# A change to a kernel

A Trainium2 kernel in raw Bass. Each change is traced through the code before it is run; then its result is given, and at the end why.

## The inputs

The reference program's inputs, by name, type and shape:

~~~text
x: float32 [16, 256, 256]
ctx_512: float32 [16, 256, 128]
L0_attn_Wq: float32 [256, 256]
L0_attn_Wk: float32 [256, 256]
L0_attn_Wv: float32 [256, 256]
L0_attn_lambda_params: float32 [4]
L0_attn_g1: float32 [256]
L0_attn_g2: float32 [16]
L0_attn_g3: float32 [256]
L0_attn_W1: float32 [256, 256]
L0_attn_W2: float32 [256, 256]
L0_xattn_Wq: float32 [256, 256]
L0_xattn_bq: float32 [256]
L0_xattn_Wk: float32 [128, 256]
L0_xattn_bk: float32 [256]
L0_xattn_Wv: float32 [128, 256]
L0_xattn_bv: float32 [256]
L0_ffn_wi: float32 [1024, 256]
L0_ffn_bi: float32 [1024]
L0_ffn_wo: float32 [256, 1024]
L0_ffn_bo: float32 [256]
L0_ffn_lora_A: float32 [8, 16, 256]
L0_ffn_lora_B: float32 [8, 1024, 16]
L0_ffn_gate_w: float32 [8, 256]
L0_ffn_gate_b: float32 [8]
~~~

## The kernel

This version passes the check below. Parts that the changes do not touch are left out, as marked.

~~~python
from contextlib import ExitStack
import numpy as np
import concourse.bass as bass
from concourse import mybir
F32 = mybir.dt.float32
F32R = mybir.dt.float32r
BF16 = mybir.dt.bfloat16
I32 = mybir.dt.int32
ALU = mybir.AluOpType
ACT = mybir.ActivationFunctionType
AX_X = mybir.AxisListType.X
P = 128
UNITS = 16
T = 256
TT = T // P
SU = UNITS // 2
ST = 2 * TT
SW = ST * P
D = 256
KD = D // P
H, HD = 16, 16
GT = P // H
GROUPS = T // GT
TG = 4
SETS = 2
PG = P // (TG * SETS)
ROUNDS = 2
GR = PG // ROUNDS
HT = H * TG
VALUES = KD * SETS * TG
C = 128
FF = 1024
FT = FF // P
EX, R = 8, 16
LN_EPS = 1e-5
RMS_EPS = float(np.finfo(np.float32).eps)
NEWTON = 3
ROOTS = 2 + 3 * NEWTON
FIRST_ROOT = float(0x5F3759DF)
LAMBDA_INIT = 0.8 - 0.6 * float(np.exp(-0.3 * (1 - 1)))
HEAD_SCALE = 1.0 / float(np.sqrt(D // 2))
SLOT_FULL = 16 * (UNITS // 2)
SLOT_FULL_QK = 16 * 4 * (UNITS // 4)
SLOT_FULL_V = 16 * VALUES * (UNITS // 4)
class Unit:
    def __init__(self, pair, offset, least):
        self.pair, self.offset = pair, offset
        self.index = 2 * pair + offset
        self.slot = offset % 2
        self.turn = pair + offset // 2
        self.least = least
    def has(self, back):
        return self.least >= back
    def later(self, n, units):
        return self.index + n < units
def nth(u, per_unit, k, loops=0):
    return u.index * per_unit + (k + loops * UNITS * per_unit)
def landed(u, dmas=1, loops=0):
    return u.turn * (16 * dmas) + 16 * dmas + loops * SLOT_FULL * dmas
def over_units(eng, units, stages, first=0):
    last = max(lag for lag, _ in stages)
    deepest = 4 if last <= 2 and first <= 4 else 6
    assert last + 2 <= deepest and units % 2 == 0
    def step(t, pair=None):
        for lag, emit in stages:
            if pair is not None:
                emit(Unit(pair, t - lag, deepest - lag))
            elif 0 <= t - lag < units:
                emit(Unit(0, t - lag, t - lag))
    for t in range(first, deepest):
        step(t)
    with eng.Fori(deepest // 2, units // 2) as pair:
        for t in range(2):
            step(t, pair)
    for t in range(units, units + last):
        step(t)
def go(n, *emits):
    for emit in emits:
        emit(Unit(0, n, n))
def over_all(units, stages, first, steps):
    for t in range(first, steps):
        for lag, emit in stages:
            if 0 <= t - lag < units:
                emit(Unit(0, t - lag, t - lag))
def decoder(nc, x, ctx_512, Wq, Wk, Wv, lam, g1, g2, g3, W1, W2,
            xWq, xbq, xWk, xbk, xWv, xbv, wi, bi, wo, bo, lora_A, lora_B, gate_w, gate_b, out):
    assert x.shape == (UNITS, T, D)
    with ExitStack() as ctx:
        names = set()
        def sb(name, shape, dt=F32, where=ctx):
            return where.enter_context(nc.sbuf_tensor(name, shape, dt))
        def sem(name):
            assert name not in names
            names.add(name)
            return ctx.enter_context(nc.semaphore(name))
        pairs = [ctx.enter_context(nc.psum_tensor(f"banks{i}", [P, 2, 512], F32)) for i in range(4)]
        bank = [pairs[i // 2][:, i % 2] for i in range(8)]
        def pair(name, shape, where=ctx):
            return [sb(name + "_hi", shape, F32R, where), sb(name + "_lo", shape, F32R, where)]
# ... lines 100 to 129 left out
        w_d = nc.dram_tensor("attn_scratch", (UNITS, T, D), F32).ap()
        x1_d = nc.dram_tensor("x1_scratch", (UNITS, T, D), F32).ap()
        def tiles(dram):
            return dram.rearrange("u (i p) f -> u p i f", p=P)
# ... lines 134 to 136 left out
        MIX = 21720
        LATE = 10240
        LAST_RAW = 30704
        SPREAD = 13200
        PROJECT = 21720
        def below(name, words, where):
            if words:
                sb("below_" + name, [P, words], F32, where)
# ... lines 145 to 225 left out
        with ExitStack() as a:
# ... lines 227 to 230 left out
            m_aT = [pair(f"m_aT{i}", [P, KD, T], a) for i in range(2)]
            m_g = sb("m_g", [P, 512], F32, a)
            m_hT = [pair(f"m_hT{i}", [P, KD, T], a) for i in range(2)]
            m_y = sb("m_y", [P, 2, TT, D], F32, a)
            brow = sb("brow", [P, D], F32, a)
# ... lines 236 to 240 left out
        m_turned, m_hi, m_lo = sem("m_turned"), sem("m_hi"), sem("m_lo")
        m_h, m_gelu, m_ghi, m_glo = sem("m_h"), sem("m_gelu"), sem("m_ghi"), sem("m_glo")
        m_o, m_yd = sem("m_o"), sem("m_yd")
        with ExitStack() as a:
# ... lines 245 to 318 left out
        def blocks(key, rows, k):
            return [nat[key][:, m, k * P:(k + 1) * P] for m in rows]
# ... lines 321 to 327 left out
        EARLY = len(jobs)
        QKV = 2 * KD
# ... lines 330 to 358 left out
        N_QKV, N_EARLY, N_SMALL, N_LATE, N_ROWS = 3, 5, 4, 2, 4
        f_chain = sem("f_chain")
        s_passed = sem("waits_passed")
        def apart(eng):
            eng.sem_inc(s_passed, 1)
        QB = (6, 7, 6, 6)
        VB = (7, 3)
        XB = (7, 2)
        TB = (0, 1, 0, 1)
        TURNED, HIDDEN, MIXED = 6, 7, 2
        LAST = len(jobs) - 4
        def job_bank(n):
            if n < QKV:
                return bank[(n + 2) % 4]
            return bank[n % 2 if n < LAST else 3 - 2 * (n % 2)]
        BIAS = 3
        SHARED = 5
        FILLED, WHOLE = 5, 10
        def flat_x(ap):
            return ap[:, :, :, :].rearrange("p a i (b n) -> p (a i b) n", n=P)
        def flat(ap):
            return ap.rearrange("p a b -> p (a b)")
        def but_first_two(emit):
            return lambda u: None if isinstance(u.index, int) and u.index < 2 else emit(u)
# ... lines 383 to 385 left out
            def load_x(h):
                def emit(u):
                    if h == 0 and u.has(2):
                        sp.wait_ge(p_norm, nth(u, 1, -1))
                        apart(sp)
                    sp.dma_start(xin[:, u.slot, TT * h:TT * h + TT], x_s[u.index][:, TT * h:TT * h + TT]).then_inc(p_in[u.slot], 16)
                return emit
# ... lines 393 to 468 left out
            def load_mx(u):
                if u.has(2):
                    sp.wait_ge(m_xad, nth(u, 1, -1))
                apart(sp)
                sp.dma_start(m_x[:, u.slot], x_t[u.index]).then_inc(m_xin[u.slot], 16)
            def store_x1(u):
                sp.wait_ge(m_yd, nth(u, 1, 1))
                apart(sp)
                sp.dma_start(x1_t[u.index], m_y[:, u.slot]).then_inc(kept[u.slot], 16)
# ... lines 478 to 500 left out
            def load_second(first):
                for e in range(first, first + 2):
                    sp.dma_start(nat["lb"][:, :, e, :], lora_B[e].rearrange("(m p) r -> p m r", p=P)).then_inc(s_w["lb"], 16)
            def load_bias(u):
                sp.dma_start(borow[:, :], bo.rearrange("(a n) -> a n", a=1).broadcast_to([P, D])).then_inc(s_w["rows"], 16)
# ... lines 506 to 564 left out
            def store_out(u):
                sp.wait_ge(f_yd, nth(u, 2, 2))
                apart(sp)
                sp.dma_start(out_t[u.index], f_xb[:, u.slot]).then_inc(stored[u.slot], 16)
# ... lines 569 to 572 left out
        def product(pe, acc, left, right, first=True, last=True, skip=False):
            for n, (a, b) in enumerate(((1, 0), (0, 1), (0, 0))):
                ins = pe.matmul(acc, left(a), right(b), start=first and n == 0, stop=last and n == 2,
                                skip_group_check=skip)
            return ins
        @block.tensor
        def _(pe):
# ... lines 580 to 619 left out
            def turn(dst, tile):
                for k in range(KD):
                    for i in range(TT):
                        ins = pe.transpose(dst[:, k * T + i * P:k * T + (i + 1) * P],
                                           tile[:, i, k * P:(k + 1) * P], identf[:, :])
                return ins
# ... lines 626 to 743 left out
            def mixed(u):
                pe.wait_ge(m_glo, nth(u, 1, 1))
                if u.has(1):
                    pe.wait_ge(m_yd, nth(u, 1, 0))
# ... lines 748 to 752 left out
                for i in range(TT):
                    for k in range(KD):
                        ins = product(pe, mixed_bank[:, i * D:(i + 1) * D],
                                      lambda p: m_hT[u.slot][p][:, k, i * P:(i + 1) * P],
                                      lambda p: w2T[p][:, k, :], k == 0, k == KD - 1)
                ins.then_inc(m_o, 1)
# ... lines 759 to 765 left out
            def turn_cx(u):
                pe.wait_ge(c_norm, nth(u, 1, 1))
                pe.wait_ge(c_clo, nth(u, 1, 1))
                turn(bank[4], c_xn).then_inc(c_turned, 1)
# ... lines 770 to 776 left out
            def queries(u):
                pe.wait_ge(c_lo, nth(u, 1, 1))
                for k in range(KD):
                    ins = product(pe, bank[4][:, 0:T], lambda p: mT[p][:, k, :],
                                  lambda p: c_xT[p][:, k, :], k == 0, k == KD - 1)
                ins.then_inc(c_u, 1)
# ... lines 783 to 792 left out
            def turn_p(u):
                pe.wait_ge(c_pd, nth(u, 2, 2))
                turn(bank[5], c_p).then_inc(c_pturned, 1)
# ... lines 796 to 806 left out
            def crossed(u):
                pe.wait_ge(c_olo, nth(u, 1, 1))
                for i in range(TT):
                    ins = product(pe, bank[5][:, i * D:(i + 1) * D],
                                  lambda p: c_oT[p][:, i * P:(i + 1) * P], lambda p: xwv[p][:, :])
                ins.then_inc(c_f, 1)
            def turn_f(u):
                pe.wait_ge(f_norm, nth(u, 1, 1))
                if u.has(1):
                    pe.wait_ge(f_adm, nth(u, 3, -1))
                turn(bank[0], f_xn).then_inc(f_turned, 1)
# ... lines 818 to 843 left out
            HB = (6, 3, 2, 3)
# ... lines 845 to 1006 left out
        def _(act):
# ... lines 1008 to 1010 left out
            def high_parts(first, last):
                for n in range(first, last):
                    blks, dst, at, k = jobs[n]
                    act.wait_ge(s_turn, n + 1)
                    act.activation(target(dst[0], at), from_bank(job_bank(n), blks, at), ACT.Copy,
                                   scale=g1c[:, k:k + 1] if k is not None else 1.0).then_inc(s_whi, 1)
            def copy_fold():
                act.wait_ge(s_fold, 1)
                act.activation(flat(xqT[:, :, :]), bank[4][:, :], ACT.Copy).then_inc(s_foldc, 1)
                act.activation(flat(xkT[:, :, :]), bank[5][:, 0:2 * C], ACT.Copy).then_inc(s_foldc, 1)
            def lambda_exp():
                act.wait_ge(s_lam, 1)
                act.activation(lexp[:, :], lprod[:, :], ACT.Exp).then_inc(s_lamexp, 1)
# ... lines 1024 to 1030 left out
            def p_split(k):
                def emit(u):
                    if k == 0 and u.has(1):
                        act.wait_ge(p_qkd, nth(u, 4, 0))
                        act.wait_ge(p_vd, nth(u, KD, 0))
                    act.wait_ge(p_turned, nth(u, KD, k + 1))
                    act.activation(p_xT[0][:, k, :], bank[XB[k]][:, :], ACT.Copy).then_inc(p_hi, 1)
                return emit
# ... lines 1039 to 1078 left out
            def m_split(u):
                act.wait_ge(m_turned, nth(u, 1, 1))
                if u.has(2):
                    act.wait_ge(m_h, nth(u, 1, -1))
                act.activation(flat(m_aT[u.slot][0][:, :, :]), bank[TURNED][:, :], ACT.Copy).then_inc(m_hi, 1)
            def m_gelus(u):
                act.wait_ge(m_h, nth(u, 1, 1))
                if u.has(1):
                    act.wait_ge(m_glo, nth(u, 1, 0))
                else:
                    act.wait_ge(p_fin, 4 * SU)
                act.activation(m_g[:, :], bank[HIDDEN][:, :], ACT.Gelu).then_inc(m_gelu, 1)
                act.wait_ge(m_gelu, nth(u, 1, 1))
                if u.has(2):
                    act.wait_ge(m_o, nth(u, 1, -1))
                act.activation(flat(m_hT[u.slot][0][:, :, :]), m_g[:, :], ACT.Copy).then_inc(m_ghi, 1)
            def normalised(u, nmrd, mean_rstd, rstd, src, dst, done):
                act.wait_ge(nmrd, nth(u, 1, 1))
                for i in range(TT):
                    ins = act.activation(dst[:, i], src[:, i], ACT.Identity, bias=mean_rstd[:, i:i + 1], scale=rstd[:, i:i + 1])
                ins.then_inc(done, 1)
            def c_normalise(u):
                if u.has(1):
                    act.wait_ge(c_turned, nth(u, 1, 0))
                    act.wait_ge(c_rrd, nth(u, 1, 0))
                normalised(u, c_nmrd, c_nm, c_rs, c_x[:, u.slot], c_xn, c_norm)
            def c_context(u):
                act.wait_ge(c_cturned, nth(u, 1, 1))
                if u.has(1):
                    act.wait_ge(c_s, nth(u, 1, 0))
                act.activation(c_cT[0][:, :], bank[4][:, 0:T], ACT.Copy).then_inc(c_chi, 1)
            def c_queries(u):
                act.wait_ge(c_u, nth(u, 1, 1))
                if u.has(1):
                    act.wait_ge(c_s, nth(u, 1, 0))
                act.activation(c_uT[0][:, :], bank[4][:, 0:T], ACT.Identity, bias=bqk[:, 0:1]).then_inc(c_uhi, 1)
            def c_split(u):
                act.wait_ge(c_turned, nth(u, 1, 1))
                if u.has(1):
                    act.wait_ge(c_u, nth(u, 1, 0))
                act.activation(flat(c_xT[0][:, :, :]), bank[4][:, :], ACT.Copy).then_inc(c_hi, 1)
# ... lines 1120 to 1127 left out
            def c_psplit(u):
                act.wait_ge(c_pturned, nth(u, 1, 1))
                if u.has(1):
                    act.wait_ge(c_o, nth(u, 1, 0))
                act.activation(flat(c_pT[0][:, :, :]), bank[5][:, :], ACT.Copy).then_inc(c_phi, 1)
            def c_osplit(u):
                act.wait_ge(c_o, nth(u, 1, 1))
                if u.has(1):
                    act.wait_ge(c_f, nth(u, 1, 0))
                act.activation(c_oT[0][:, :], bank[0][:, 0:T], ACT.Copy).then_inc(c_ohi, 1)
            def f_normalise(u):
                if u.has(1):
                    act.wait_ge(f_turned, nth(u, 1, 0))
                normalised(u, f_nmrd, f_nm, f_rs, c_y[:, u.slot], f_xn, f_norm)
            def f_split(u):
                act.wait_ge(f_turned, nth(u, 1, 1))
                if u.has(2):
                    act.wait_ge(f_base, nth(u, 4, -4))
                act.activation(flat(f_xT[u.slot][0][:, :, :]), bank[0][:, :], ACT.Copy).then_inc(f_hi, 1)
            def f_adapters(u):
                act.wait_ge(f_la, nth(u, 1, 1))
                if u.has(1):
                    act.wait_ge(f_adm, nth(u, 3, -1))
                act.activation(f_a[:, :], bank[1][:, T:2 * T], ACT.Copy).then_inc(f_ad_, 1)
            def f_exps(u):
                act.wait_ge(f_top1, nth(u, 1, 1))
                if u.has(1):
                    act.wait_ge(f_md, nth(u, 2, 0))
                act.activation(flat(f_ex[:, :, :]), flat(f_sh[:, :, :]), ACT.Exp).then_inc(f_exd, 1)
            def f_adhigh(u):
                act.wait_ge(f_adm, nth(u, 3, 3))
                if u.has(2):
                    act.wait_ge(f_more, nth(u, 4, -4))
                act.activation(flat(f_adT[u.slot][0][:, :, :]), flat(f_ad[:, :, :]), ACT.Copy).then_inc(f_adhi, 1)
            HB = (6, 3, 2, 3)
# ... lines 1163 to 1182 left out
            def bias_copied():
                act.wait_ge(s_brow, 1)
                act.activation(brow[:, :], bank[BIAS][:, 0:D], ACT.Copy).then_inc(s_browd, 1)
            def head_squares(u):
                act.wait_ge(h_wnd, nth(u, 4, 4))
                act.activation(flat(h_wT[:, u.slot, 0:H // 2, :]), flat(h_wn[:, u.slot]), ACT.Square).then_inc(h_sqd, 1)
# ... lines 1189 to 1319 left out
        def _(dve):
            dve.memset(mhalf[:, :], -0.5).then_inc(s_half, 1)
            dve.memset(onesw[:, :], 1.0).then_inc(s_small, 1)
            def low_parts(first, last):
                for n in range(first, last):
                    blks, dst, at, k = jobs[n]
                    dve.wait_ge(s_whi, n + 1)
                    turned, hi = from_bank(job_bank(n), blks, at), target(dst[0], at).bitcast(F32)
                    if k is None:
                        dve.tensor_tensor(target(dst[1], at), turned, hi, ALU.subtract).then_inc(s_wlo, 1)
                    else:
                        lo = target(dst[1], at)
                        parts = [(lo[:, c], turned[:, c], hi[:, c]) for c in range(4 if at[0] == "heads" else 2)]
                        for to, src, high in parts:
                            ins = dve.scalar_tensor_tensor(out=to, in0=src, scalar=g1c[:, k:k + 1], in1=high,
                                                           op0=ALU.mult, op1=ALU.subtract)
                        ins.then_inc(s_wlo, 1)
            def moments(u, stats, src, st, mv, done):
                for i in range(TT):
                    ins = dve.bn_stats(st[:, i, :], src[:, i, :])
                ins.then_inc(stats, 1)
                dve.wait_ge(stats, nth(u, 1, 1))
                apart(dve)
                for i in range(TT):
                    ins = dve.bn_aggr(mv[:, i, :], st[:, i, :])
                ins.then_inc(done, 1)
            def low(u, hi_done, hi, lo, src, done):
                dve.wait_ge(hi_done, nth(u, 1, 1))
                dve.tensor_tensor(lo, src, hi.bitcast(F32), ALU.subtract).then_inc(done, 1)
            def p_moments(u):
                dve.wait_ge(p_in[u.slot], landed(u, 2))
                for i in range(ST):
                    ins = dve.bn_stats(p_st[:, i, :], xin[:, u.slot, i, :])
                ins.then_inc(p_stats, 1)
                if u.has(1):
                    dve.wait_ge(p_rstd, nth(u, 1, 0))
                    dve.wait_ge(p_norm, nth(u, 1, 0))
                dve.wait_ge(p_stats, nth(u, 1, 1))
                apart(dve)
                for i in range(ST):
                    ins = dve.bn_aggr(p_mv[:, i, :], p_st[:, i, :])
                ins.then_inc(p_var, 1)
            def p_normalise(u):
                if u.has(1):
                    dve.wait_ge(p_turned, nth(u, KD, 0))
                dve.wait_ge(p_rstd, nth(u, 1, 1))
                for i in range(ST):
                    ins = dve.tensor_scalar(p_xn[:, i, :], xin[:, u.slot, i, :], p_mv[:, i, 0:1],
                                            p_rs[:, i:i + 1], ALU.subtract, ALU.mult)
                ins.then_inc(p_norm, 1)
            def p_low(k):
                def emit(u):
                    dve.wait_ge(p_hi, nth(u, KD, k + 1))
                    dve.tensor_tensor(p_xT[1][:, k, :], bank[XB[k]][:, :], p_xT[0][:, k, :].bitcast(F32),
                                      ALU.subtract).then_inc(p_lo, 1)
                return emit
            def p_elus(c):
                def emit(u):
                    dve.wait_ge(p_expd, nth(u, 4, c + 1))
                    dve.scalar_tensor_tensor(out=p_exp[:, c % 2], in0=bank[QB[c]][:, :], scalar=0.0,
                                             in1=p_exp[:, c % 2], op0=ALU.max, op1=ALU.add).then_inc(p_elud, 1)
                return emit
            def make_masks():
                dve.wait_ge(s_const, 1)
                dve.tensor_reduce(tokmask[:, :], identf[:, :].rearrange("p (j t) -> p t j", t=TG), AX_X, ALU.add).then_inc(s_mask, 1)
                dve.tensor_reduce(elow[:, :], identf[:, 0:P // 2], AX_X, ALU.add).then_inc(s_mask, 1)
                dve.wait_ge(s_mask, 2)
                dve.tensor_copy(blockmask[:, :].rearrange("p (n t) -> p n t", t=TG),
                                tokmask[:, :].rearrange("p (o t) -> p o t", o=1).broadcast_to([P, 512 // TG, TG]))
                dve.tensor_scalar(ehigh[:, :], elow[:, :], -1.0, 1.0, ALU.mult, ALU.add).then_inc(s_mask, 1)
            def make_small():
                dve.wait_ge(s_w["small"], 16 * N_SMALL)
                dve.tensor_tensor(lprod[:, :], lamt[:, 0:4:2], lamt[:, 1:4:2], ALU.mult).then_inc(s_lam, 1)
                dve.wait_ge(s_small, 1)
                for k in range(2):
                    ins = dve.tensor_scalar(bkwide[:, k, :], onesw[:, :], bkc[:, k:k + 1], None, ALU.mult)
                ins.then_inc(s_small, 1)
                dve.tensor_scalar(g2row[:, :], g2raw[:, :], 1.0 - LAMBDA_INIT, None, ALU.mult)
            def make_headfac():
                dve.wait_ge(s_lamexp, 1)
                dve.tensor_tensor(ldiff[:, :], lexp[:, 1:2], lexp[:, 0:1], ALU.subtract).then_inc(s_lam, 1)
                dve.wait_ge(s_lam, 2)
                dve.tensor_scalar(qfac[:, :], ldiff[:, :], LAMBDA_INIT, HEAD_SCALE, ALU.subtract, ALU.mult).then_inc(s_mask, 1)
                dve.wait_ge(s_mask, 4)
                dve.tensor_tensor(ehigh[:, :], ehigh[:, :], qfac[:, :], ALU.mult).then_inc(s_mask, 1)
                dve.wait_ge(s_mask, 5)
                dve.scalar_tensor_tensor(out=headfac[:, :], in0=elow[:, :], scalar=HEAD_SCALE, in1=ehigh[:, :],
                                         op0=ALU.mult, op1=ALU.add).then_inc(s_foldlo, 1)
            def low_fold():
                dve.wait_ge(s_folde, 5)
                dve.tensor_tensor(flat(mT[1][:, :, :]), bank[4][:, 0:2 * C], flat(mT[0][:, :, :]).bitcast(F32),
                                  ALU.subtract).then_inc(s_foldlo, 1)
                dve.tensor_tensor(xwv[1][:, :], nat["xv"][:, 0, :], xwv[0][:, :].bitcast(F32), ALU.subtract).then_inc(s_foldlo, 1)
                dve.wait_ge(s_foldlo, 3)
                for b in (4, 5):
                    ins = dve.memset(bank[b][:, :], 0.0)
                ins.then_inc(h_zeroed, 1)
            def head_masked(r, s):
                def emit(u):
                    if s == 0:
                        dve.wait_ge(h_sd, nth(u, ROUNDS, r + 1))
                        if u.has(1):
                            dve.wait_ge(h_ed, nth(u, ROUNDS, r + 1 - ROUNDS))
                    dve.tensor_tensor(h_sm[:, r, 2 * s:2 * s + 2], pairs[s][:, :, :],
                                      blockmask[:, :].rearrange("p (o n) -> p o n", o=1).broadcast_to([P, 2, 512]),
                                      ALU.mult).then_inc(h_smd, 1)
                return emit
            def m_low(u):
                low(u, m_hi, flat(m_aT[u.slot][0][:, :, :]), flat(m_aT[u.slot][1][:, :, :]), bank[TURNED][:, :], m_lo)
            def m_gsplit(u):
                hi, lo = (flat(m_hT[u.slot][p][:, :, :]) for p in range(2))
                dve.wait_ge(m_ghi, nth(u, 1, 1))
                dve.tensor_tensor(lo, m_g[:, :], hi.bitcast(F32), ALU.subtract).then_inc(m_glo, 1)
            def m_residual(u):
                dve.wait_ge(m_o, nth(u, 1, 1))
                dve.wait_ge(m_xad, nth(u, 1, 1))
                if u.has(2):
                    dve.wait_ge(kept[u.slot], u.turn * 16)
                dve.tensor_tensor(flat(m_y[:, u.slot]), bank[TURNED if u.index < SHARED else MIXED][:, :], flat(m_xa[:, u.slot]), ALU.add).then_inc(m_yd, 1)
            def spread_bias():
                dve.wait_ge(s_w["rows"], 16 * N_ROWS)
                dve.tensor_copy(bwide[0][:, :, :], bic[:, :].rearrange("p (f o) -> p f o", o=1).broadcast_to([P, FT, P])).then_inc(s_bwide, 1)
                dve.wait_ge(s_bwide, 1)
                dve.tensor_tensor(bwide[1][:, :, :], bic[:, :].rearrange("p (f o) -> p f o", o=1).broadcast_to([P, FT, P]),
                                  bwide[0][:, :, :].bitcast(F32), ALU.subtract).then_inc(s_bwide, 1)
            def clear_gate():
                for k in range(2):
                    dve.wait_ge(h_qkin[1][k], SLOT_FULL_QK)
                dve.memset(nat["gw"][:, 0, :], 0.0).then_inc(s_half, 1)
            def gate_beside():
                dve.wait_ge(s_wlo, LAST + 2)
                dve.tensor_copy(gwT[0][:, :, EX:2 * EX], gwT[1][:, :, 0:EX].bitcast(F32)).then_inc(f_beside, 1)
            def c_moments(u):
                dve.wait_ge(c_xin[u.slot], landed(u))
                if u.has(1):
                    dve.wait_ge(c_nmrd, nth(u, 1, 0))
                moments(u, c_stats, c_x[:, u.slot], c_st, c_mv, c_var)
            def c_low(u):
                low(u, c_hi, flat(c_xT[0][:, :, :]), flat(c_xT[1][:, :, :]), bank[4][:, :], c_lo)
            def c_clow(u):
                low(u, c_chi, c_cT[0][:, :], c_cT[1][:, :], bank[4][:, 0:T], c_clo)
            def c_usplit(u):
                dve.wait_ge(c_uhi, nth(u, 1, 1))
                dve.scalar_tensor_tensor(out=c_uT[1][:, :], in0=bank[4][:, 0:T], scalar=bqk[:, 0:1],
                                         in1=c_uT[0][:, :].bitcast(F32), op0=ALU.add,
                                         op1=ALU.subtract).then_inc(c_ulo, 1)
            def c_constant(u):
                dve.wait_ge(c_rrd, nth(u, 1, 1))
                dve.tensor_reduce(c_r[:, :], c_rr[:, :, :], AX_X, ALU.add).then_inc(c_rd, 1)
            def c_max(u):
                dve.wait_ge(c_s, nth(u, 1, 1))
                dve.tensor_reduce(c_mx[:, :], bank[5][:, :].rearrange("p (i k) -> p i k", i=TT),
                                  AX_X, ALU.max).then_inc(c_mxd, 1)
                dve.wait_ge(c_mxd, nth(u, 1, 1))
                dve.wait_ge(c_rd, nth(u, 1, 1))
                dve.scalar_tensor_tensor(out=c_mr[:, :], in0=c_r[:, :], scalar=bqbk[:, 0:1], in1=c_mx[:, :],
                                         op0=ALU.add, op1=ALU.add).then_inc(c_mrd, 1)
                dve.wait_ge(c_mrd, nth(u, 1, 1))
                if u.has(1):
                    dve.wait_ge(c_pd, nth(u, 2, 0))
                dve.scalar_tensor_tensor(out=c_nb[:, :], in0=c_r[:, :], scalar=bqbk[:, 0:1], in1=c_mr[:, :],
                                         op0=ALU.add, op1=ALU.subtract).then_inc(c_nbd, 1)
            def c_plow(u):
                dve.wait_ge(c_pd, nth(u, 2, 2))
                if u.has(1):
                    dve.wait_ge(c_yd, nth(u, 2, 0))
                dve.reciprocal(c_inv[:, :], c_sum[:, :]).then_inc(c_invd, 1)
                low(u, c_phi, flat(c_pT[0][:, :, :]), flat(c_pT[1][:, :, :]), bank[5][:, :], c_plo)
            def c_olow(u):
                low(u, c_ohi, c_oT[0][:, :], c_oT[1][:, :], bank[0][:, 0:T], c_olo)
            def c_residual(u):
                dve.wait_ge(c_f, nth(u, 1, 1))
                dve.wait_ge(c_xbd, nth(u, 1, 1))
                dve.wait_ge(c_invd, nth(u, 1, 1))
                if u.has(2):
                    dve.wait_ge(f_xbd, nth(u, 1, -1))
                    dve.wait_ge(f_norm, nth(u, 1, -1))
                for i in range(TT):
                    dve.scalar_tensor_tensor(out=c_y[:, u.slot, i], in0=bank[5][:, i * D:(i + 1) * D],
                                             scalar=c_inv[:, i:i + 1], in1=c_x[:, u.slot, i],
                                             op0=ALU.mult, op1=ALU.add).then_inc(c_yd, 1)
            def f_moments(u):
                dve.wait_ge(c_yd, nth(u, 2, 2))
                if u.has(1):
                    dve.wait_ge(f_nmrd, nth(u, 1, 0))
                moments(u, f_stats, c_y[:, u.slot], f_st, f_mv, f_var)
            def f_low(u):
                low(u, f_hi, flat(f_xT[u.slot][0][:, :, :]), flat(f_xT[u.slot][1][:, :, :]), bank[0][:, :], f_lo)
            chain = {"n": 0, "sem": f_chain}
            LINKS = 11
            def link(u, ins):
                chain["n"] += 1
                ins.then_inc(chain["sem"], 1)
                dve.wait_ge(chain["sem"], nth(u, LINKS, chain["n"]))
            def f_shift(u):
                chain["n"] = 0
                dve.wait_ge(f_lg1, nth(u, 1, 1))
                dve.wait_ge(f_ad_, nth(u, 1, 1))
                both = bank[1][:, 0:TT * 2 * EX].rearrange("p (i e) -> p i e", i=TT)
                link(u, dve.tensor_tensor(f_lg[:, :, :], both[:, :, EX:2 * EX],
                                          gbrow[:, :].rearrange("p (o e) -> p o e", o=1).broadcast_to([P, TT, EX]), ALU.add))
                link(u, dve.tensor_tensor(f_lg[:, :, :], f_lg[:, :, :], both[:, :, 0:EX], ALU.add))
                link(u, dve.tensor_reduce(f_mx[:, :], f_lg[:, :, :], AX_X, ALU.max))
                dve.tensor_tensor(f_sh[:, :, :], f_lg[:, :, :],
                                  f_mx[:, :].rearrange("p (i o) -> p i o", o=1).broadcast_to([P, TT, EX]),
                                  ALU.subtract).then_inc(f_top1, 1)
            def f_rank(u):
                dve.wait_ge(f_exd, nth(u, 1, 1))
                link(u, dve.tensor_reduce(f_sm[:, :], f_ex[:, :, :], AX_X, ALU.add))
                link(u, dve.reciprocal(f_iv[:, :], f_sm[:, :]))
                ins = dve.tensor_tensor(f_sc[:, :, :], f_ex[:, :, :],
# ... lines 1531 to 1564 left out
            def f_masked(u):
# ... lines 1566 to 1572 left out
                dve.wait_ge(f_adm, nth(u, 3, 2))
                dve.tensor_tensor(f_ad[:, 1], f_ad[:, 1], f_ad[:, 0], ALU.subtract).then_inc(f_adm, 1)
            def f_adlow(u):
                hi, lo = (flat(f_adT[u.slot][p][:, :, :]) for p in range(2))
                dve.wait_ge(f_adhi, nth(u, 1, 1))
                dve.tensor_tensor(lo, flat(f_ad[:, :, :]), hi.bitcast(F32), ALU.subtract).then_inc(f_adlo, 1)
            HB = (6, 3, 2, 3)
            def total(j):
                def emit(u):
                    dve.wait_ge(f_more, nth(u, 4, j + 1))
                    dve.wait_ge(f_h1d, nth(u, 4, j + 1))
                    if j >= 2 or u.has(1):
                        dve.wait_ge(f_hlo, nth(u, 4, j - 1))
                    for c in range(2):
                        f = 2 * j + c
                        ins = dve.scalar_tensor_tensor(out=f_hs[:, j % 2, c * T:(c + 1) * T], in0=bank[HB[j]][:, c * T:(c + 1) * T],
                                                       scalar=nbic[:, f:f + 1], in1=f_h1[:, j % 2, c * T:(c + 1) * T],
                                                       op0=ALU.max, op1=ALU.add)
                    ins.then_inc(f_hsd, 1)
                return emit
            def f_residual(u):
                dve.wait_ge(f_fed, nth(u, 4, 4))
                dve.wait_ge(f_xbd, nth(u, 1, 1))
                for i in range(TT):
                    dve.scalar_tensor_tensor(out=f_xb[:, u.slot, i], in0=bank[7][:, i * D:(i + 1) * D],
                                             scalar=f_vs[:, u.slot, i:i + 1], in1=f_xb[:, u.slot, i],
                                             op0=ALU.mult, op1=ALU.add).then_inc(f_yd, 1)
            def bias_made(u):
                if not isinstance(u.index, int) or u.index:
                    return
                dve.wait_ge(s_w["rows"], 16 * (N_ROWS + 1))
                dve.wait_ge(s_browd, 1)
                dve.scalar_tensor_tensor(out=borow[:, :], in0=borow[:, :], scalar=2.0, in1=brow[:, :],
                                         op0=ALU.mult, op1=ALU.add).then_inc(s_borow, 1)
                dve.wait_ge(s_borow, 1)
                dve.tensor_scalar(nbic[:, :], bic[:, :], -1.0, None, ALU.mult).then_inc(s_borow, 1)
                dve.wait_ge(s_borow, 2)
            def head_sums(u):
                dve.wait_ge(h_sqd, nth(u, 1, 1))
                if u.has(1):
                    dve.wait_ge(h_rhd, nth(u, ROOTS, 0))
                dve.tensor_reduce(h_ss[:, :], flat(h_wT[:, u.slot, 0:H // 2, :]).rearrange("p (n e) -> p n e", e=HD),
                                  AX_X, ALU.add).then_inc(h_ssd, 1)
            def head_newton(u):
                def step(ins, k):
                    ins.then_inc(h_rhd, 1)
                    dve.wait_ge(h_rhd, nth(u, ROOTS, k))
                dve.wait_ge(h_ssd, nth(u, 1, 1))
                if u.has(1):
                    dve.wait_ge(h_n1d, nth(u, 1, 0))
                step(dve.tensor_scalar(h_ms[:, :], h_ss[:, :], 1.0 / HD, RMS_EPS, ALU.mult, ALU.add), 1)
                step(dve.tensor_scalar(h_rh[:, :].bitcast(I32), h_ms[:, :].bitcast(I32), -0.5, FIRST_ROOT, ALU.mult, ALU.add), 2)
                for n in range(NEWTON):
                    step(dve.scalar_tensor_tensor(out=h_ss[:, :], in0=h_rh[:, :], scalar=-0.5, in1=h_ms[:, :],
                                                  op0=ALU.mult, op1=ALU.mult), 3 * n + 3)
                    step(dve.tensor_tensor(h_ss[:, :], h_ss[:, :], h_rh[:, :], ALU.mult), 3 * n + 4)
                    step(dve.scalar_tensor_tensor(out=h_rh[:, :], in0=h_ss[:, :], scalar=1.5, in1=h_rh[:, :],
                                                  op0=ALU.add, op1=ALU.mult), 3 * n + 5)
            def head_normal(u):
                rows = flat(h_wn[:, u.slot]).rearrange("p (n e) -> p n e", e=HD)
                dve.tensor_tensor(rows, rows, h_rh[:, :].rearrange("p (n o) -> p n o", o=1).broadcast_to([P, ST * H, HD]),
                                  ALU.mult).then_inc(h_n1d, 1)
            def head_gain(u):
                dve.wait_ge(h_n1d, nth(u, 1, 1))
                rows = flat(h_wn[:, u.slot]).rearrange("p (n e) -> p n e", e=HD)
                dve.tensor_tensor(rows, rows, g2row[:, :].rearrange("p (o e) -> p o e", o=1).broadcast_to([P, ST * H, HD]),
                                  ALU.mult).then_inc(h_atd, 1)
            def head_added(u):
                dve.wait_ge(h_t3d, nth(u, 1, 1))
                rows = flat(h_wn[:, u.slot])
                dve.tensor_tensor(rows, rows, flat(h_t3[:, :, :]), ALU.mult).then_inc(h_a2d, 1)
            go(0, p_moments, p_normalise)
            low_parts(0, 2)
            go(0, p_low(0), p_low(1))
            low_parts(2, QKV)
            make_small()
            make_masks()
            make_headfac()
            go(1, p_moments)
            go(0, p_elus(0))
            go(1, p_normalise)
            low_parts(QKV, EARLY)
            go(0, p_elus(1), p_elus(2), p_elus(3))
            low_parts(EARLY, EARLY + 2)
            go(1, p_low(0), p_low(1))
            go(2, p_moments)
            low_parts(EARLY + 2, EARLY + 4)
            go(1, p_elus(0))
            go(2, p_normalise)
            go(1, p_elus(1))
            low_parts(EARLY + 4, EARLY + 6)
            go(1, p_elus(2))
            low_parts(EARLY + 6, EARLY + 8)
            low_fold()
            go(0, head_masked(0, 0), head_masked(0, 1))
            go(3, p_moments)
            go(1, p_elus(3))
            go(2, p_low(0), p_low(1), p_elus(0))
            go(0, head_masked(1, 0), head_masked(1, 1))
            go(3, p_normalise)
            go(2, p_elus(1), p_elus(2))
            go(1, head_masked(0, 0))
            over_all(SU, [(4, head_masked(0, 1)), (1, p_moments), (6, head_newton), (3, p_elus(3)), (2, p_low(0)),
                          (2, p_low(1)), (6, head_normal), (6, head_gain), (5, head_sums), (2, p_elus(0)),
                          (4, head_masked(1, 0)), (4, head_masked(1, 1)), (1, p_normalise), (2, p_elus(1)),
                          (2, p_elus(2)), (3, head_masked(0, 0)), (6, head_added)], FILLED, WHOLE)
            go(6, head_masked(0, 1))
            go(4, head_newton)
            go(7, p_elus(3))
            go(4, head_normal, head_gain)
            go(0, m_low)
            go(1, m_low)
            go(0, m_gsplit)
            go(6, head_masked(1, 0), head_masked(1, 1))
            go(2, m_low)
            go(4, head_added)
            go(1, m_gsplit)
            go(7, head_masked(0, 0), head_masked(0, 1))
            clear_gate()
            go(0, m_residual)
            go(5, head_sums, head_newton)
            go(3, m_low)
            go(2, m_gsplit)
            go(5, head_normal)
            go(1, m_residual)
            go(5, head_gain)
            go(0, c_moments)
            go(4, m_low)
            go(6, head_sums)
            go(7, head_masked(1, 0), head_masked(1, 1))
            go(2, m_residual)
            go(3, m_gsplit)
            go(6, head_newton)
            go(5, m_low, head_added)
            go(4, m_gsplit)
            go(3, m_residual)
            go(6, head_normal)
            go(0, c_clow)
            go(6, m_low, head_gain)
            go(0, c_constant)
            go(4, m_residual)
            go(5, m_gsplit)
            go(1, c_moments)
            go(7, m_low)
            go(0, c_low)
            go(5, m_residual)
            go(7, head_sums)
            go(6, m_gsplit)
            go(7, head_newton)
            go(8, m_low)
            go(6, m_residual)
            go(7, m_gsplit)
            go(6, head_added)
            go(9, m_low)
            go(7, head_normal, m_residual)
            go(8, m_gsplit)
            go(7, head_gain)
            go(0, c_usplit)
            go(10, m_low)
            go(8, m_residual)
            go(0, c_max)
            go(1, c_clow)
            go(9, m_gsplit)
            go(11, m_low)
            go(7, head_added)
            spread_bias()
            go(9, m_residual)
            go(10, m_gsplit)
            go(12, m_low)
            go(0, c_plow)
            go(1, c_low)
            go(10, m_residual)
            go(11, m_gsplit)
            low_parts(LAST, LAST + 1)
            go(13, m_low)
            go(12, m_gsplit)
            low_parts(LAST + 1, LAST + 2)
            gate_beside()
            go(11, m_residual)
            go(0, c_olow, c_residual)
            low_parts(LAST + 2, LAST + 3)
            go(14, m_low)
            go(12, m_residual)
            low_parts(LAST + 3, LAST + 4)
            go(13, m_gsplit)
            go(15, m_low)
            go(13, m_residual)
            go(14, m_gsplit, m_residual)
            go(15, m_gsplit, m_residual)
            over_units(dve, UNITS, [(2, f_moments), (4, total(2)), (1, c_usplit), (4, total(3)), (1, c_constant), (3, f_masked),
                                    (1, c_max), (3, f_adlow), (0, c_moments), (2, f_low), (3, f_gate), (0, c_clow), (1, c_plow),
                                    (3, total(0)), (3, total(1)), (1, c_olow), (2, f_shift), (0, c_low), (1, c_residual),
                                    (2, f_rank), (2, bias_made), (4, f_residual)], 2)
        @block.gpsimd
        def _(pool):
            pool.memset(identf[:, :], 0.0).then_inc(s_cleared, 1)
            pool.memset(tril[:, :, :], 1.0).then_inc(s_cleared, 1)
            pool.wait_ge(s_cleared, 2)
            pool.affine_select(out=identf[:, :], in_=identf[:, :], compare_op=ALU.not_equal, fill=1.0, base=0,
                               pattern=[[-1, P]], channel_multiplier=1).then_inc(s_const, 1)
            def rstd(u, step_sem, ready, src, scale, add, tmp, out_ap, width, done, loops=0):
                pool.wait_ge(*ready)
                apart(pool)
                pool.tensor_scalar(tmp, src, scale, add, ALU.mult, ALU.add).then_inc(step_sem, 1)
                pool.wait_ge(step_sem, nth(u, 1, 1, loops))
                pool.tensor_tensor(out_ap, tmp, mhalf[:, 0:width], ALU.pow).then_inc(done, 1)
            def p_rstds(u):
                if u.has(1):
                    pool.wait_ge(p_norm, nth(u, 1, 0))
                rstd(u, p_ved, (p_var, nth(u, 1, 1)), p_mv[:, :, 1], 1.0 + RMS_EPS, RMS_EPS * LN_EPS,
                     p_ve[:, :], p_rs[:, :], ST, p_rstd)
            def p_final(c):
                def emit(u):
                    pool.wait_ge(p_elud, nth(u, 4, c + 1))
                    if c == 0 and not u.has(1):
                        pool.wait_ge(s_foldlo, 1)
                    if c == 0 and u.has(2):
                        for k in range(2):
                            pool.wait_ge(h_qkin[u.slot][k], u.turn * 64)
                    apart(pool)
                    pool.tensor_scalar(p_qk[:, u.slot, c], p_exp[:, c % 2], -1.0, headfac[:, 0:1] if c < KD else 1.0,
                                       ALU.add, ALU.mult).then_inc(p_fin, 1)
                return emit
            def m_with_x(u):
                if u.index == 0:
                    pool.wait_ge(p_turned, KD * SU)
                pool.wait_ge(m_win[u.slot], landed(u))
                pool.wait_ge(m_xin[u.slot], landed(u))
                if u.has(2):
                    pool.wait_ge(m_yd, nth(u, 1, -1))
                pool.tensor_tensor(flat(m_xa[:, u.slot]), flat(m_w[:, u.slot]), flat(m_x[:, u.slot]), ALU.add).then_inc(m_xad, 1)
            def scales(u, step_sem, var, mv, tmp, rs, nm, rstd_done, mean_done):
                rstd(u, step_sem, (var, nth(u, 1, 1)), mv[:, :, 1], 1.0, LN_EPS, tmp, rs, TT, rstd_done)
                pool.wait_ge(rstd_done, nth(u, 1, 1))
                apart(pool)
                for i in range(TT):
                    ins = pool.tensor_scalar(nm[:, i:i + 1], mv[:, i, 0:1], rs[:, i:i + 1], -1.0, ALU.mult, ALU.mult)
                ins.then_inc(mean_done, 1)
            def c_rstds(u):
                if u.has(1):
                    pool.wait_ge(c_norm, nth(u, 1, 0))
                scales(u, c_ved, c_var, c_mv, c_ve[:, :], c_rs[:, :], c_nm[:, :], c_rstd, c_nmrd)
            def c_constant(u):
                pool.wait_ge(c_norm, nth(u, 1, 1))
                if u.has(1):
                    pool.wait_ge(c_rd, nth(u, 1, 0))
                pool.tensor_tensor(c_rr[:, :, :], c_xn[:, :, :],
                                   wbkrow[:, :].rearrange("p (o n) -> p o n", o=1).broadcast_to([P, TT, D]), ALU.mult).then_inc(c_rrd, 1)
            def c_natural(u):
                pool.wait_ge(c_cin[u.slot], landed(u))
                if u.has(1):
                    pool.wait_ge(c_o, nth(u, 1, 0))
                hi, lo = (flat(c_ch[p][:, :, :]) for p in range(2))
                apart(pool)
                pool.tensor_scalar(hi, flat(c_c[:, u.slot]), 1.0, 0.0, ALU.mult, ALU.add).then_inc(c_cnhi, 1)
                pool.wait_ge(c_cnhi, nth(u, 1, 1))
                pool.tensor_tensor(lo, flat(c_c[:, u.slot]), hi.bitcast(F32), ALU.subtract).then_inc(c_cnlo, 1)
            def c_with_bias(u):
                if isinstance(u.index, int) and u.index == 0:
                    pool.wait_ge(s_w["rows"], 16 * N_ROWS)
                pool.wait_ge(c_norm, nth(u, 1, 1))
                for i in range(TT):
                    ins = pool.tensor_tensor(c_x[:, u.slot, i], c_x[:, u.slot, i], bvrow[:, :], ALU.add)
                ins.then_inc(c_xbd, 1)
            def f_rstds(u):
                if u.has(1):
                    pool.wait_ge(f_norm, nth(u, 1, 0))
                scales(u, f_ved, f_var, f_mv, f_ve[:, :], f_rs[:, :], f_nm[:, :], f_rstd, f_nmrd)
            def remainder(j):
                def emit(u):
                    pool.wait_ge(f_hhi, nth(u, 4, j + 1))
                    if u.has(1):
                        pool.wait_ge(f_fed, nth(u, 4, j - 3))
                    elif j == 0:
                        pool.wait_ge(m_yd, UNITS)
                    hi, lo = (flat(f_hT[p][:, 2 * j:2 * j + 2, :]) for p in range(2))
                    pool.tensor_tensor(lo, f_hs[:, j % 2], hi.bitcast(F32), ALU.subtract).then_inc(f_hlo, 1)
                return emit
            def head_rthird(u):
                if u.has(1):
                    pool.wait_ge(h_t3d, nth(u, 1, 0))
                rstd(u, h_m3d, (h_s3d, nth(u, ST, ST)), h_s3[:, :], 1.0 / D, RMS_EPS, h_m3[:, :], h_r3[:, :], ST, h_r3d)
            go(0, p_rstds)
            pool.affine_select(out=tril[:, :, :], in_=tril[:, :, :], compare_op=ALU.is_gt, fill=0.0, base=0,
                               pattern=[[1, EX], [-1, EX]], channel_multiplier=0)
            pool.wait_ge(s_const, 1)
            pool.tensor_copy(identb[:, :], identf[:, :])
            go(1, p_rstds)
            go(0, p_final(0), p_final(1), p_final(2), p_final(3))
            go(2, p_rstds)
            go(1, p_final(0), p_final(1))
            over_all(SU, [(4, p_final(2)), (4, p_final(3)), (2, p_rstds), (3, p_final(0)), (7, head_rthird),
                          (3, p_final(1))], FILLED, WHOLE)
            go(6, p_final(2), p_final(3))
            go(7, p_final(0))
            go(3, head_rthird)
            go(7, p_final(1), p_final(2))
            go(0, m_with_x)
            go(1, m_with_x)
            go(7, p_final(3))
            go(4, head_rthird)
            go(2, m_with_x)
            go(3, m_with_x)
            go(0, c_rstds)
            go(5, head_rthird)
            go(0, c_constant)
            go(4, m_with_x)
            go(0, c_natural, c_with_bias)
            go(5, m_with_x)
            go(6, m_with_x, head_rthird)
            go(1, c_rstds)
            go(7, m_with_x)
            go(1, c_constant)
            go(8, m_with_x)
            go(1, c_with_bias)
            go(9, m_with_x)
            go(7, head_rthird)
            go(10, m_with_x)
            go(11, m_with_x)
            go(12, m_with_x)
            go(13, m_with_x)
            go(14, m_with_x)
            go(15, m_with_x)
            c_natural(Unit(0, 1, 1))
            f_rstds(Unit(0, 0, 0))
            over_units(pool, UNITS, [(4, remainder(3)), (0, c_rstds), (0, c_natural), (3, remainder(0)), (0, c_with_bias),
                                     (3, remainder(1)), (0, c_constant), (1, f_rstds), (3, remainder(2))], 2)
_INS = ["x", "ctx_512", "L0_attn_Wq", "L0_attn_Wk", "L0_attn_Wv", "L0_attn_lambda_params", "L0_attn_g1",
        "L0_attn_g2", "L0_attn_g3", "L0_attn_W1", "L0_attn_W2", "L0_xattn_Wq", "L0_xattn_bq", "L0_xattn_Wk",
        "L0_xattn_bk", "L0_xattn_Wv", "L0_xattn_bv", "L0_ffn_wi", "L0_ffn_bi", "L0_ffn_wo", "L0_ffn_bo",
        "L0_ffn_lora_A", "L0_ffn_lora_B", "L0_ffn_gate_w", "L0_ffn_gate_b"]
def kernel(**inputs):
    import numpy as _np
    import concourse.bacc as _bacc
    from concourse import mybir as _mybir
    from concourse.bass_utils import run_bass_kernel_spmd as _run
    nc = _bacc.Bacc("TRN2", target_bir_lowering=False, num_devices=1)
    arrays, args = {}, []
    for name in _INS:
        a = _np.ascontiguousarray(inputs[name])
        arrays[f"in_{name}_dram"] = a
        args.append(nc.dram_tensor(f"in_{name}_dram", a.shape, _mybir.dt.from_np(a.dtype), kind="ExternalInput").ap())
    out = nc.dram_tensor("out_0_dram", (16, 256, 256), _mybir.dt.float32, kind="ExternalOutput").ap()
    decoder(nc, *args, out)
    r = _run(nc, [arrays], core_ids=[0])
    return r.results[0]["out_0_dram"]
~~~

## The check

Each version is built for the chip and then run in the instruction-level simulator with its race detector on. The run must end, and the outputs must be finite and agree with the reference within bounds. A version can fail by a data race, a semaphore race, a deadlock, NaN or inf, wrong values, a read of memory that it has not written, or a refusal by the build. The simulator fills memory that was never written with NaN and refuses most reads of bytes that still belong to an earlier tile.

## Change 1, to the kernel above

~~~diff
--- before.py
+++ after.py
@@ -1426,10 +1426,6 @@
                 return emit
             def m_low(u):
                 low(u, m_hi, flat(m_aT[u.slot][0][:, :, :]), flat(m_aT[u.slot][1][:, :, :]), bank[TURNED][:, :], m_lo)
-            def m_gsplit(u):
-                hi, lo = (flat(m_hT[u.slot][p][:, :, :]) for p in range(2))
-                dve.wait_ge(m_ghi, nth(u, 1, 1))
-                dve.tensor_tensor(lo, m_g[:, :], hi.bitcast(F32), ALU.subtract).then_inc(m_glo, 1)
             def m_residual(u):
                 dve.wait_ge(m_o, nth(u, 1, 1))
                 dve.wait_ge(m_xad, nth(u, 1, 1))
@@ -1682,17 +1678,14 @@
             go(4, head_normal, head_gain)
             go(0, m_low)
             go(1, m_low)
-            go(0, m_gsplit)
             go(6, head_masked(1, 0), head_masked(1, 1))
             go(2, m_low)
             go(4, head_added)
-            go(1, m_gsplit)
             go(7, head_masked(0, 0), head_masked(0, 1))
             clear_gate()
             go(0, m_residual)
             go(5, head_sums, head_newton)
             go(3, m_low)
-            go(2, m_gsplit)
             go(5, head_normal)
             go(1, m_residual)
             go(5, head_gain)
@@ -1701,51 +1694,41 @@
             go(6, head_sums)
             go(7, head_masked(1, 0), head_masked(1, 1))
             go(2, m_residual)
-            go(3, m_gsplit)
             go(6, head_newton)
             go(5, m_low, head_added)
-            go(4, m_gsplit)
             go(3, m_residual)
             go(6, head_normal)
             go(0, c_clow)
             go(6, m_low, head_gain)
             go(0, c_constant)
             go(4, m_residual)
-            go(5, m_gsplit)
             go(1, c_moments)
             go(7, m_low)
             go(0, c_low)
             go(5, m_residual)
             go(7, head_sums)
-            go(6, m_gsplit)
             go(7, head_newton)
             go(8, m_low)
             go(6, m_residual)
-            go(7, m_gsplit)
             go(6, head_added)
             go(9, m_low)
             go(7, head_normal, m_residual)
-            go(8, m_gsplit)
             go(7, head_gain)
             go(0, c_usplit)
             go(10, m_low)
             go(8, m_residual)
             go(0, c_max)
             go(1, c_clow)
-            go(9, m_gsplit)
             go(11, m_low)
             go(7, head_added)
             spread_bias()
             go(9, m_residual)
-            go(10, m_gsplit)
             go(12, m_low)
             go(0, c_plow)
             go(1, c_low)
             go(10, m_residual)
-            go(11, m_gsplit)
             low_parts(LAST, LAST + 1)
             go(13, m_low)
-            go(12, m_gsplit)
             low_parts(LAST + 1, LAST + 2)
             gate_beside()
             go(11, m_residual)
@@ -1754,11 +1737,10 @@
             go(14, m_low)
             go(12, m_residual)
             low_parts(LAST + 3, LAST + 4)
-            go(13, m_gsplit)
             go(15, m_low)
             go(13, m_residual)
-            go(14, m_gsplit, m_residual)
-            go(15, m_gsplit, m_residual)
+            go(14, m_residual)
+            go(15, m_residual)
             over_units(dve, UNITS, [(2, f_moments), (4, total(2)), (1, c_usplit), (4, total(3)), (1, c_constant), (3, f_masked),
                                     (1, c_max), (3, f_adlow), (0, c_moments), (2, f_low), (3, f_gate), (0, c_clow), (1, c_plow),
                                     (3, total(0)), (3, total(1)), (1, c_olow), (2, f_shift), (0, c_low), (1, c_residual),
@@ -1793,6 +1775,10 @@
                     pool.tensor_scalar(p_qk[:, u.slot, c], p_exp[:, c % 2], -1.0, headfac[:, 0:1] if c < KD else 1.0,
                                        ALU.add, ALU.mult).then_inc(p_fin, 1)
                 return emit
+            def m_gsplit(u):
+                hi, lo = (flat(m_hT[u.slot][p][:, :, :]) for p in range(2))
+                pool.wait_ge(m_ghi, nth(u, 1, 1))
+                pool.tensor_tensor(lo, m_g[:, :], hi.bitcast(F32), ALU.subtract).then_inc(m_glo, 1)
             def m_with_x(u):
                 if u.index == 0:
                     pool.wait_ge(p_turned, KD * SU)
@@ -1869,30 +1855,46 @@
             go(7, p_final(1), p_final(2))
             go(0, m_with_x)
             go(1, m_with_x)
+            go(0, m_gsplit)
             go(7, p_final(3))
             go(4, head_rthird)
             go(2, m_with_x)
+            go(1, m_gsplit)
             go(3, m_with_x)
+            go(2, m_gsplit)
             go(0, c_rstds)
             go(5, head_rthird)
             go(0, c_constant)
             go(4, m_with_x)
+            go(3, m_gsplit)
             go(0, c_natural, c_with_bias)
             go(5, m_with_x)
+            go(4, m_gsplit)
             go(6, m_with_x, head_rthird)
+            go(5, m_gsplit)
             go(1, c_rstds)
             go(7, m_with_x)
+            go(6, m_gsplit)
             go(1, c_constant)
             go(8, m_with_x)
+            go(7, m_gsplit)
             go(1, c_with_bias)
             go(9, m_with_x)
+            go(8, m_gsplit)
             go(7, head_rthird)
             go(10, m_with_x)
+            go(9, m_gsplit)
             go(11, m_with_x)
+            go(10, m_gsplit)
             go(12, m_with_x)
+            go(11, m_gsplit)
             go(13, m_with_x)
+            go(12, m_gsplit)
             go(14, m_with_x)
+            go(13, m_gsplit)
             go(15, m_with_x)
+            go(14, m_gsplit)
+            go(15, m_gsplit)
             c_natural(Unit(0, 1, 1))
             f_rstds(Unit(0, 0, 0))
             over_units(pool, UNITS, [(4, remainder(3)), (0, c_rstds), (0, c_natural), (3, remainder(0)), (0, c_with_bias),
~~~

### Trace

1. The diff, hunk by hunk.
- DVE definitions: `m_gsplit` is removed. It reads `m_g` and `m_hT[slot][0]`, writes `m_hT[slot][1]`, waits on `m_ghi` and increments `m_glo`.
- DVE schedule: the sixteen `m_gsplit` calls for units 0 to 15 go, while `m_low`, `m_residual` and the rest keep their order.
- Pool definitions: the same function is added with `pool.` in place of `dve.`.
- Pool schedule: sixteen calls are added. The first lies between `go(1, m_with_x)` and `go(7, p_final(3))`, the others between the `m_with_x` calls, and 14 and 15 after `go(15, m_with_x)`.

2. Operand legality. `m_g` is `sb("m_g", [P, 512], F32, a)`. `m_hT` is a `pair`, made of F32R SBUF tensors of 2 x 256 = 512 words. No operand lies in PSUM, so the Trainium skill's rule that GpSimd cannot touch PSUM is kept. `remainder` already runs the same form on Pool, an F32 operand minus a bitcast F32R into an F32R low part. Allocation is unchanged.

3. Waits that leave DVE. Each removed block carried `wait_ge(m_ghi, n+1)`. Does a DVE instruction still need it? `m_low(u)` writes `m_aT[slot][1]` and has its own `m_hi` wait. That wait stands behind ACT's `m_split`, which for `u.has(2)` waits `m_h >= u-1`, so unit u-2's hidden product has read the old pair. `m_residual` waits on `m_o` and `m_xad`, and `m_o` follows `m_glo` through `mixed`. The printed DVE users have their own edges.

4. Overwrite edges of the moved access. ACT rewrites `m_g` after `m_glo >= u`, which Pool's write completion now supplies. The slot of `m_hT[1]` is rewritten at u+2 after `m_ghi >= u+3`; ACT's second half waited `m_o >= u+1` before that, so the matmuls of unit u are done. For u = 2 these numbers are `m_glo >= 2`, `m_o >= 1` and `m_ghi >= 3`. These edges hold.

5. Pool order against `m_with_x`. `m_with_x(u)` waits `m_yd >= u-1` for u >= 2, which needs the split of unit u-2. `m_with_x(2)` follows split 0, `m_with_x(3)` follows split 1, `m_with_x(8)` follows split 6 and `m_with_x(15)` follows split 13. No cycle arises from this pair.

6. Pool order against what feeds `m_ghi`. The question is whether the first split can be reached and satisfied. Pool executes `pool.wait_ge(m_ghi, nth(u, 1, 1))`, with value 0*1+1 = 1. The printed increment of `m_ghi` is at the end of ACT's `m_gelus`. For unit 0, `Unit(0, 0, 0)` has `least` 0, so `u.has(1)` is false and the else branch runs: `act.wait_ge(p_fin, 4 * SU)`. `SU` = 16 // 2 = 8, so the threshold is 32.

7. `p_fin` is counted along the Pool queue; each `p_final` adds 1.
- `go(0, ...)` gives 4, total 4.
- `go(1, p_final(0), p_final(1))` gives 2, total 6.
- `over_all(SU, ..., FILLED, WHOLE)` runs t = 5..9. Lag 4 gives parts 2 and 3 of units 1..5, 10 increments; lag 3 gives parts 0 and 1 of units 2..6, 10 increments. Total 26.
- `go(6, p_final(2), p_final(3))` gives 28.
- `go(7, p_final(0))` gives 29, and `go(7, p_final(1), p_final(2))` gives 31.
- `go(7, p_final(3))` gives 32.
The threshold is met only by the last one, and `go(0, m_gsplit)` now stands in front of it.

8. The cycle closes. Pool holds at `m_ghi >= 1` with `p_fin` = 31. ACT holds in `m_gelus(0)` at `p_fin >= 32`, before the Gelu and before `m_ghi`. `p_final(3)` of unit 7 is behind Pool's own wait. In the version before, DVE held the `m_ghi` wait and Pool stayed free to issue it. Could a left-out line raise `p_fin`? An extra increment would make 32 stop meaning all 8 x 4 parts, and the printed count is exactly 32.

9. Remaining places. Later splits sit before `c_rstds`, `c_natural` and `head_rthird`, but none of them is reached. ACT's full schedule and parts of `mixed` and `hidden` are left out; neither can supply `m_ghi` for unit 0 ahead of its own wait.

10. Weighing. Operands and overwrite edges look sound. The circular wait between Pool and ACT over `p_fin` and `m_ghi` depends on no timing and occurs on every schedule. The forecast is a hang before the first mixed unit finishes.

Verdict before the run: it deadlocks (chance of passing: 3 in 100).

### Result

The version deadlocked.

~~~text
DeadlockException: Deadlock detected!
simulate(): machine quiescent with 44 timeline(s) still parked — deadlock:
  core 0 I-3235: parked on SemWait { wait: SyncWait { sync_type: semaphore, id: 157, ant_name: Some("h_wn"), wait_mode: sem_ge_imm, wait_value: Some(24), wait_reg: None }, receive_overhead_ns: 29 }
  core 0 I-413: parked on SemWait { wait: SyncWait { sync_type: semaphore, id: 142, ant_name: Some("p_fin"), wait_mode: sem_ge_imm, wait_value: Some(32), wait_reg: None }, receive_overhead_ns: 0 }
  core 0 I-6744: parked on SemWait { wait: SyncWait { sync_type: semaphore, id: 142, ant_name: Some("p_fin"), wait_mode: sem_ge_imm, wait_value: Some(32), wait_reg: None }, receive_overhead_ns: 8 }
[cut]
~~~

## Why change 1 failed

Another version passed the same check. Against the failing version:

~~~diff
--- before.py
+++ after.py
@@ -1855,8 +1855,8 @@
             go(7, p_final(1), p_final(2))
             go(0, m_with_x)
             go(1, m_with_x)
+            go(7, p_final(3))
             go(0, m_gsplit)
-            go(7, p_final(3))
             go(4, head_rthird)
             go(2, m_with_x)
             go(1, m_gsplit)
~~~

Pool issues `go(0, m_gsplit)` before `go(7, p_final(3))`. The split starts with `pool.wait_ge(m_ghi, nth(u, 1, 1))`, which for unit 0 waits for 1. The only printed increment of `m_ghi` ends `m_gelus` on ACT. For unit 0, `u.has(1)` is false, so ACT first executes `act.wait_ge(p_fin, 4 * SU)`, a wait for 32.

The calls ahead of the split give 4 + 2 + 20 + 2 + 1 + 2 = 31 increments of `p_fin`. The 32nd belongs to `p_final(3)` of unit 7, behind Pool's own wait. Pool waits for ACT and ACT waits for Pool.

The message prints two waits on `p_fin` with `wait_value: Some(32)`. One is likely the ACT wait. The other and the `h_wn` wait are likely left-out waits stuck behind the same stall. Pool's `m_ghi` wait is not in the printed part.

The repair puts `go(7, p_final(3))` before `go(0, m_gsplit)`, so `p_fin` reaches 32 first. That cures the cycle and silences nothing.

The deciding rule comes from the code: a wait cannot be met by an increment that its own queue issues after it. The Trainium skill's page on PSUM calls the GpSimd queue strict FIFO, so a chip would hang too (not run).

The trace in hindsight. The forecast was right. Steps 6 to 8 decided it: the threshold 4 * 8 = 32, the count 4, 6, 26, 28, 29, 31 before the split, and the last increment behind Pool's own wait. The recount agrees. One slip lies in step 4: with its own formulas, u = 2 gives `m_o >= 3` and `m_ghi >= 5`. The `m_o >= 1` and `m_ghi >= 3` it prints are the waits of unit 2 itself, which rewrites the slot of unit 0. The edges hold either way.

Step 2's "an F32 operand" in `remainder` rests on the left-out declaration of `f_hs`; the printed split in `c_natural` is of the same form but its declarations are left out too. Step 8 asked whether an unseen line raises `p_fin`. The waits parked at 32 answer that: nothing brought it to 32. The pass after one swap also settles, for the simulator, the doubts over operands, overwrites and the order against `m_with_x` in steps 2 to 5.

To carry over. When a block with a wait moves to another engine's queue, follow the awaited semaphore back to its producer and that producer's own waits, and count whether any needed increment is issued on the new queue behind the moved block.
